# A change to a kernel

A Trainium2 kernel in raw Bass. Each change is traced through the code before it is run; then its result is given, and at the end why.

## The kernel

This version passes the check below. Parts that the changes do not touch are left out, as marked.

~~~python
from contextlib import ExitStack
import numpy as np
import concourse.bass as bass
import concourse.mybir as mybir
F32 = mybir.dt.float32
F32R = mybir.dt.float32r
ALU = mybir.AluOpType
ACT = mybir.ActivationFunctionType
X = mybir.AxisListType.X
P = 128
D = 256
KC = D // P
B = 2
# ... lines 14 to 21 left out
S = 64
SHIFT = 64
E = 3
RH = 512
MC = E * RH // P
# ... lines 27 to 37 left out
N_MOD = 38
# ... lines 39 to 41 left out
M_HB = 48
N_MC = 62
# ... lines 44 to 46 left out
C_COND = 118
N_COL = 122
# ... lines 49 to 57 left out
def build(nc, out, g):
    es = ExitStack()
    with es:
        base = (nc.sbuf_base + 63) // 64 * 64
        top = [base]
        def at(name, shape, dt, offset):
            return nc.alloc_sbuf_tensor_at(name, shape, dt, offset=offset)
        def keep(name, shape, dt=F32):
            size = int(np.prod(shape[1:])) * 4
            o = top[0]
            top[0] = o + (size + 31) // 32 * 32
            return at(name, shape, dt, o)
        def region(size):
            o = top[0]
            top[0] += size
            return o
        def sem(name):
            return es.enter_context(nc.semaphore(name))
        ident = keep("ident", [P, P])
# ... lines 77 to 82 left out
        sel3 = keep("sel3", [E, E, P])
        b2 = keep("b2", [E, D])
        vb2 = keep("vb2", [P, D])
        vb3 = keep("vb3", [P, D])
        rb = keep("rb", [P, E])
        colT = keep("colT", [P, N_COL])
        mod2 = keep("mod2", [P, B, N_MC])
        kT2 = keep("kT2", [P, 3, KC, B, S])
        v_ctx2 = keep("v_ctx2", [P, B, 3, HC, 32])
        kw2 = keep("kw2", [P, KC, B, S])
        N_VW = E * RH + D + E
        vw2 = keep("vw2", [S, B, N_VW])
        rc2 = keep("rc2", [P, B, E])
        mod = keep("mod", [P, N_MC])
        v_ctx = keep("v_ctx", [P, 3, HC, 32])
        kw = keep("kw", [P, KC, S])
        kT = keep("kT", [P, 3, KC, S])
        rc = keep("rc", [P, E])
        x = keep("x", [P, T, D])
        s_sel = at("s_sel", [P, 4, 4, P], F32, top[0])
        hT = keep("hT", [P, NB, KC, BLK])
        st = keep("st", [P, NB, TB, 6])
        mv = keep("mv", [P, NB, TB, 2])
        ve = keep("ve", [P, NB, TB])
        rstd = keep("rstd", [P, NB, TB])
        mx = keep("mx", [P, 2, H])
        mm = keep("mm", [P, 2, T])
        mh = keep("mh", [P, 2, T], F32R)
        fr = keep("fr", [P, 2, TB, 4])
        r1m = keep("r1m", [P, NB, TB])
        lg = keep("lg", [P, NB, TB, E])
        rm = keep("rm", [P, NB, TB])
        RA = region(40 * 1024 + 64)
        RC1 = region(34 * 1024)
        RC2 = region(24 * 1024)
        RF = region(48 * 1024)
        assert top[0] <= nc.sbuf_usable_end, (top[0], nc.sbuf_usable_end)
        K1 = 1024
        def weights(start, items):
            made, o = [], start
            for name, shape in items:
                made.append(at(name, shape, F32, o))
                o += (int(np.prod(shape[1:])) * 4 + 31) // 32 * 32
            return made, o
        (wq0, wp0, w1, wg1, wr, w2, wg2, wout, wv2, wqk2), e0 = weights(RA, [
            ("wq0", [P, KC, D]), ("wp0", [P, KC, D]), ("w1", [P, E, KC, RH]), ("wg1", [P, KC, D]),
            ("wr", [P, KC, E]), ("w2", [P, MC, D]), ("wg2", [P, KC, D]), ("wout", [P, KC, D]),
            ("wv2", [P, KC, D]), ("wqk2", [P, KC, 2 * D])])
        assert e0 <= RC1
        (wproj, wqc, wcp, wm1, wm2, wqkv3, wso, wq3, wco), e1 = weights(RC1, [
            ("wproj", [P, KC, D]), ("wqc", [P, KC, D]), ("wcp", [P, KC, D]), ("wm1", [P, KC, HID]),
            ("wm2", [P, NC_HID, D]), ("wqkv3", [P, KC, 3 * D]), ("wso", [P, KC, D]), ("wq3", [P, KC, D]),
            ("wco", [P, KC, D])])
# ... lines 136 to 152 stand in the diff
        oT = at("oT", [P, NB, KC, BLK], F32, RF + 8 * K1)
        ring = at("ring", [P, 4, BLK], F32, RF + 16 * K1)
        kblk = at("kblk", [P, KC, HC, S], F32, RF + 16 * K1)
        rs = at("rs", [P, BLK], F32, RF + 20 * K1)
        m8 = at("m8", [P, 2, H, TOPK], F32, RF + 22 * K1)
        prob = at("prob", [P, 2, 1024], F32, RF + 24 * K1)
        probT = at("probT", [P, 2, HC, P], F32, RF + 32 * K1)
        vx = at("vx", [P, HC, 64], F32, RF + 40 * K1)
        o_tok = at("o_tok", [P, 2, D], F32, RF + 42 * K1)
        wprobT = at("wprobT", [P, 2, HC, P], F32, RF + 32 * K1)
        wkblk = at("wkblk", [P, 2, HC, P], F32, RF + 40 * K1)
        vw = at("vw", [S, N_VW], F32, RC2)
        p1T = at("p1T", [S, NB, BLK], F32, RC2 + 8 * K1)
        gT = at("gT", [P, NB, KC, BLK], F32, RC2 + 12 * K1)
        g1 = [at("g1_0", [P, KC, BLK], F32, RC2 + 20 * K1), at("g1_1", [P, KC, BLK], F32, RF + 44 * K1)]
        p1 = at("p1", [P, NB, TB, S], F32, RF + 24 * K1)
        pT = at("pT", [E, NB, BLK], F32, RF + 26 * K1)
        p_bc = at("p_bc", [P, NB, E, BLK], F32, RF + 32 * K1)
        rT = [at("rT_0", [P, KC, BLK], F32, RF + 44 * K1), at("rT_1", [P, KC, BLK], F32, RC2 + 20 * K1)]
        qx = at("qx", [P, 4, L], F32R, RA)
        kx = at("kx", [P, 4, L], F32R, RA + 16 * K1)
        dense = [at(n, [P, L], F32R, o) for n, o in (("q_hi", RC2 + 8 * K1), ("q_lo", RA + 32 * K1),
                                                     ("k_hi", RC2), ("k_lo", RC2 + 4 * K1))]
        v2 = at("v2", [P, T, H * VS + HD], F32, RC2 + 12 * K1)
        pt = at("pt", [P, 8, L], F32, RF + 16 * K1)
        accS = at("accS", [P, 2, BLK], F32, RF + 8 * K1)
        mt = at("mt", [P, T, P], F32, RF + 12 * K1)
        gate3 = [at("gate3_0", [P, 4, BLK], F32, RA), at("gate3_1", [P, 4, BLK], F32, RF + 16 * K1)]
        up3 = [at("up3_0", [P, 4, BLK], F32, RA + 8 * K1), at("up3_1", [P, 4, BLK], F32, RF + 24 * K1)]
        taken = at("taken", [P, 2, H * S], F32, RA + 16 * K1)
        prob3 = at("prob3", [P, 3, H * S], F32, RA + 24 * K1)
# ... lines 184 to 194 stand in the diff
        ln_turned, hT_ready = sem("ln_turned"), sem("hT_ready")
        q_done, qT_ready = sem("q_done"), sem("qT_ready")
        kblk_ready, s_ready, s_read, p_exp, p_turned, pT_ready = (sem(n) for n in (
            "kblk_ready", "s_ready", "s_read", "p_exp", "p_turned", "pT_ready"))
        ts_ready, ts_read, top_marked, top_sub, top_exp, top_ready, tp_turned, tpT_ready, tpv_done, to_ready, to_turned, toT_ready = (sem(n) for n in (
            "ts_ready", "ts_read", "top_marked", "top_sub", "top_exp", "top_ready", "tp_turned", "tpT_ready", "tpv_done", "to_ready", "to_turned", "toT_ready"))
        pv_done, o_ready, o_turned, oT_ready = sem("pv_done"), sem("o_ready"), sem("o_turned"), sem("oT_ready")
        y_done, yT_ready, y_turned, x_final = sem("y_done"), sem("yT_ready"), sem("y_turned"), sem("x_final")
        p1s_done, p1_sub, p1_exp, p1_ready, p1_turned, p1T_ready = (sem(n) for n in (
            "p1s_done", "p1_sub", "p1_exp", "p1_ready", "p1_turned", "p1T_ready"))
        lg_done, lg_sub, lg_exp, lg_ready, lg_turned, pT_made = (sem(n) for n in (
            "lg_done", "lg_sub", "lg_exp", "lg_ready", "lg_turned", "pT_made"))
        g1_done, g1_ready, g2_done, gT_ready, pbc_done, pbc_ready = (sem(n) for n in (
            "g1_done", "g1_ready", "g2_done", "gT_ready", "pbc_done", "pbc_ready"))
        mt_clear, ot_turned, passed = sem("mt_clear"), sem("ot_turned"), sem("passed")
        h1_done, h1_act, h1_ready, w2_done, rT_ready = (sem(n) for n in (
            "h1_done", "h1_act", "h1_ready", "w2_done", "rT_ready"))
        h2_done, h2_ready, w22_done = sem("h2_done"), sem("h2_ready"), sem("w22_done")
        h3_done, h3_read, h3_ready, w32_done = sem("h3_done"), sem("h3_read"), sem("h3_ready"), sem("w32_done")
        v_done, v_ready, v2_clear = sem("v_done"), sem("v_ready"), sem("v2_clear")
        ring_ready, ring_read, spread_read, hi_ready = (sem(n) for n in ("ring_ready", "ring_read", "spread_read", "hi_ready"))
        st_ready, pt_ready, pv2_done, acc_read, mt_ready = (sem(n) for n in (
            "st_ready", "pt_ready", "pv2_done", "acc_read", "mt_ready"))
        qk3_done, qk3_ready, v3_done, v3_ready, v3_clear = (sem(n) for n in (
            "qk3_done", "qk3_ready", "v3_done", "v3_ready", "v3_clear"))
        wk_ready, ws_ready, ws_read, wp_exp, wp_turned, wpT_ready, wpv_done, wo_ready = (sem(n) for n in (
            "wk_ready", "ws_ready", "ws_read", "wp_exp", "wp_turned", "wpT_ready", "wpv_done", "wo_ready"))
# ... lines 222 to 238 stand in the diff
                n = a.shape[0] // P
                if name in ("L0_xcond_bkv", "L2_xcond_b_kvc", "L3_xcond_b_kv"):
# ... lines 241 to 249 stand in the diff
            sp.dma_start(s_sel[:, :, :, :], g["c_sel"]).then_inc(consts_ld, 16)
            sp.dma_start(k_aug[:, :], g["c_k_aug"]).then_inc(consts_ld, 16)
            sp.dma_start(sel3[:, :, :], g["c_sel3"]).then_inc(consts_ld, 16)
            for tile, name, a, z in ((vb2, "L2_xcond_b_qkv", 2 * D, 3 * D), (vb3, "L3_xcond_b_qkv", 2 * D, 3 * D),
                                     (rb, "L1_xcond_router_b", 0, E)):
                sp.dma_start(tile[:, :], g[name][a:z].unsqueeze(0).broadcast_to([P, z - a])).then_inc(consts_ld, 16)
            for i, name in enumerate(("L0_xcond_bkv", "L2_xcond_b_kvc", "L3_xcond_b_kv")):
                sp.dma_start(s_vb[:, i, :], g[name][D:2 * D].unsqueeze(0).broadcast_to([P, D])).then_inc(consts_ld, 16)
            sp.dma_start(b2[:, :], g["L1_xcond_e_b2"]).then_inc(consts_ld, 16)
            def load_ra():
                for tile, name in ((wq0, "L0_xcond_Wq"), (wp0, "L0_xcond_Wp"), (wg2, "L1_xcond_gate_w2"),
                                   (wout, "L1_xcond_out_w")):
                    sp.dma_start(tile[:, :, :], rows(g[name])).then_inc(ra_ld, 16)
                sp.dma_start(wqk2[:, :, :], rows(g["L2_xcond_W_qkv"][:, 0:2 * D])).then_inc(ra_ld, 16)
                sp.dma_start(wv2[:, :, :], rows(g["L2_xcond_W_qkv"][:, 2 * D:3 * D])).then_inc(ra_ld, 16)
                for e in range(E):
                    sp.dma_start(w1[:, e, :, :], rows(g["L1_xcond_e_w1"][e, 0:D, :])).then_inc(ra_ld, 16)
                sp.dma_start(wg1[:, :, :], rows(g["L1_xcond_gate_w1"][0:D, :])).then_inc(ra_ld, 16)
                sp.dma_start(wr[:, :, :], rows(g["L1_xcond_router_W"][0:D, :])).then_inc(ra_ld, 16)
                sp.dma_start(w2[:, :, :], g["L1_xcond_e_w2"].rearrange("e (k p) n -> p (e k) n", p=P)).then_inc(ra_ld, 16)
            load_ra()
            sp.sem_inc(out_stored, 1)
            with sp.Fori(0, B) as b:
                xb = g["x"][b, :, :]
                sp.wait_ge(out_stored, b * 64 + 1)
                sp.dma_start(x[:, 0:TB, :], xb[SHIFT:SHIFT + BLK, :].rearrange("(t p) d -> p t d", p=P)).then_inc(x_ld[0], 16)
                sp.dma_start(x[:, TB:T - 1, :], xb[SHIFT + BLK:L - SHIFT, :].rearrange("(t p) d -> p t d", p=P)).then_inc(x_ld[1], 16)
                sp.dma_start(x[0:SHIFT, T - 1, :], xb[L - SHIFT:L, :]).then_inc(x_ld[1], 16)
                sp.dma_start(x[SHIFT:P, T - 1, :], xb[0:SHIFT, :]).then_inc(x_ld[1], 16)
                sp.wait_ge(ring_read, b * N_SCORE + N_SCORE)
                sp.wait_ge(pv2_done, b * T * NP + T * NP)
                sp.dma_start(w3a[:, :, :], rows(g["L3_xcond_w_m1"])).then_inc(rc2_ld, 16)
                sp.dma_start(w3b[:, :, :], rows(g["L3_xcond_w_m2"])).then_inc(rc2_ld, 16)
                sp.wait_ge(w32_done, b * NB * NC_HID + NC_HID)
                load_ra()
                ob = out[b, :, :]
                sp.wait_ge(x_final, b * NB + 1)
                sp.dma_start(ob[SHIFT:SHIFT + BLK, :].rearrange("(t p) d -> p t d", p=P), x[:, 0:TB, :]).then_inc(out_stored, 16)
                sp.wait_ge(x_final, b * NB + 2)
                sp.dma_start(ob[SHIFT + BLK:L - SHIFT, :].rearrange("(t p) d -> p t d", p=P), x[:, TB:T - 1, :]).then_inc(out_stored, 16)
                sp.dma_start(ob[L - SHIFT:L, :], x[0:SHIFT, T - 1, :]).then_inc(out_stored, 16)
                sp.dma_start(ob[0:SHIFT, :], x[SHIFT:P, T - 1, :]).then_inc(out_stored, 16)
            sp.wait_ge(out_stored, B * 64 + 1)
            sp.wait_ge(ra_ld, (B + 1) * N_RA)
        @block.tensor
        def _(pe):
# ... lines 296 to 298 left out
                                    start=c == 0, stop=c == KC - 1)
                return ins
            def turn_block(k, src, bank=None):
                bank = 4 * k if bank is None else bank
                for c in range(KC):
# ... lines 304 to 310 stand in the diff
            for v in range(3):
# ... lines 312 to 345 stand in the diff
                    ins = pe.matmul(ps[:, bank, slot * P:(slot + 1) * P], w[:, c, m * P:(m + 1) * P], s_ctxT[:, v, c, :, 0, :],
                                    start=c == 0, stop=c == KC - 1)
                return ins
            for m in range(KC):
                key(0, m, s_kv0, m, 0)
                key(0, KC + m, s_kvc, m, 1)
                key(1, m, s_kv3, m, 2)
                key(1, KC + m, s_k1, m, 2)
                ins = key(2, m, s_v1, m, 2)
            ins.then_inc(set_pe, 1)
            pe.wait_ge(set_dve, 4)
            for i, (bank, w) in enumerate(((3, s_kv0), (6, s_kvc), (7, s_kv3))):
                for b in range(B):
                    for c in range(KC):
                        ins = pe.matmul(ps[:, bank, b * D:(b + 1) * D], s_ctxT[:, i, c, b, :, :].rearrange("p a s -> p (a s)"),
                                        w[:, c, D:2 * D], start=c == 0, stop=c == KC - 1)
            ins.then_inc(set_pe, 1)
            pe.wait_ge(set_dve, 5)
            for i in range(KC):
                for j in range(KC):
                    ins = pe.matmul(ps[:, 0, i * P:(i + 1) * P], s_wqT[:, j, i * P:(i + 1) * P], s_k1T[:, j, :], start=j == 0, stop=j == KC - 1)
            for b in range(B):
                for c in range(KC):
                    lhsT = s_vT[:, c, b * S:(b + 1) * S]
                    st_, sp_ = c == 0, c == KC - 1
                    pe.matmul(ps[0:S, 0, D + b * 4:D + b * 4 + E], lhsT, s_rev[:, c, :], start=st_, stop=sp_)
            for b in range(B):
                for c in range(KC):
                    lhsT = s_vT[:, c, b * S:(b + 1) * S]
                    pe.matmul(ps[0:S, 1, b * D:(b + 1) * D], lhsT, s_gev[:, c, :], start=c == 0, stop=c == KC - 1)
            pe.wait_ge(set_dve, 6)
            for b in range(B):
                for e in range(E):
                    for c in range(KC):
                        lhsT = s_vT[:, c, b * S:(b + 1) * S]
# ... lines 381 to 387 stand in the diff
                    turn_block(k, xhat, bank).then_inc(ln_turned, 1)
                def query(i, k, ln_i, w):
                    pe.wait_ge(hT_ready, b * (2 * N_LN + 2) + ln_i + k + 1)
                    linear(4 * k + 2, w, 0, hT[:, k])
                    linear(4 * k + 3, w, 1, hT[:, k]).then_inc(q_done, 1)
                def residual(i, k, turn, w=None, o_wait=None, src=oT, bank=None):
# ... lines 394 to 398 left out
                    else:
                        bank = 4 * k if bank is None else bank
                        pe.wait_ge(yT_ready, b * 2 * N_RES + 2 * i + k + 1)
                        for t in range(TB):
                            for c in range(KC):
                                ins = pe.transpose(ps[:, bank + t // 2, t % 2 * D + c * P:t % 2 * D + (c + 1) * P],
                                                   yT[:, k, c, t * P:(t + 1) * P], ident[:, :])
                        ins.then_inc(y_turned, 1)
                def context_attention(i):
# ... lines 408 to 419 left out
                    def turn(t):
# ... lines 421 to 423 left out
                        for j in range(HC):
                            ins = pe.transpose(ps[:, 4 + j // 4, j % 4 * P:(j % 4 + 1) * P], prob[:, t % 2, j * P:(j + 1) * P], ident[:, :])
# ... lines 426 to 435 left out
                    def turn_outputs(t):
# ... lines 437 to 439 left out
                        for c in range(KC):
                            ins = pe.transpose(ps[:, 7, t % 2 * D + c * P:t % 2 * D + (c + 1) * P], o_tok[:, t % 2, c * P:(c + 1) * P], ident[:, :])
# ... lines 442 to 548 left out
                def take(sem, n):
# ... lines 550 to 553 left out
                    read_by[place] = sem, n
# ... lines 555 to 605 left out
                def finish(p):
                    bank = take_dve()
                    pe.wait_ge(acc_read, b * NP + p + 1)
                    for j in range(TB):
                        ins = pe.transpose(ps[:, bank, j * P:(j + 1) * P], accS[:, p % 2, j * P:(j + 1) * P], ident[:, :])
# ... lines 611 to 641 left out
                        second = uses[1]
                    if u == 5 and p >= 1:
                        finish(p - 1)
                weigh_values(T * NP - 1)
                finish(NP - 1)
                assert uses == [N_RING, N_SCORE]
# ... lines 648 to 653 stand in the diff
                    residual(2, k, True)
                for k in range(NB):
                    ln(3, k)
                for k in range(NB):
                    query(1, k, 8, wqc)
                context_attention(1)
# ... lines 660 to 849 left out
                        residual(7, 0, True, bank=6)
                    if n >= NC_HID + 2:
                        down(n - 2)
                residual(7, 1, True, bank=0)
        @block.scalar
# ... lines 855 to 875 stand in the diff
                    ins = act.activation(s_crep[:, c, bb, :], colT[:, col:col + 1].broadcast_to([P, P]), ACT.Copy)
            ins.then_inc(set_act, 1)
            act.wait_ge(set_pe, 2)
            for v in (1, 2):
                for c in range(KC):
# ... lines 881 to 886 stand in the diff
                    act.activation(vw2[:, bb, e * RH:(e + 1) * RH], ps[0:S, 2 + bb * E + e, :], ACT.Copy)
                act.activation(vw2[:, bb, MC * P:MC * P + D], ps[0:S, 1, bb * D:(bb + 1) * D], ACT.Copy)
            act.wait_ge(set_dve, 7)
            for bb in range(B):
                ins = act.activation(vw2[:, bb, MC * P + D:MC * P + D + E], ps[0:S, 0, D + bb * 4:D + bb * 4 + E], ACT.Copy)
            ins.then_inc(set_act, 1)
            act.wait_ge(set_pe, 8)
            act.wait_ge(set_act, 4)
            act.wait_ge(set_dve, 7)
            for tile, name in ((wproj, "L2_xcond_W_proj"), (wqc, "L2_xcond_W_qc"), (wcp, "L2_xcond_W_cproj"),
                               (wm1, "L2_xcond_W_mlp1"), (wm2, "L2_xcond_W_mlp2"), (wqkv3, "L3_xcond_w_qkv"),
                               (wso, "L3_xcond_w_so"), (wq3, "L3_xcond_w_q"), (wco, "L3_xcond_w_co")):
                act.dma_start(tile[:, :, :], rows(g[name])).then_inc(rc1_ld, 16)
            with act.Fori(0, B) as b:
                act.wait_ge(begun, b + 1)
                def ln(i, k, cols, bank=None):
                    bank = 4 * k if bank is None else bank
                    act.wait_ge(ln_turned, b * 2 * N_LN + 2 * i + k + 1)
                    for c in range(KC):
                        if cols is None:
                            ins = act.activation(hT[:, k, c, :], ps[:, bank + c, :], ACT.Copy)
# ... lines 908 to 911 left out
                def query(i, k, col):
                    act.wait_ge(q_done, b * 2 * N_Q + 2 * i + k + 1)
                    for c in range(KC):
                        ins = affine(qT[:, k, c, :], ps[:, 4 * k + 2 + c, :], 1.0, colT[:, col + c:col + c + 1])
# ... lines 916 to 921 left out
                def context_attention(i):
# ... lines 923 to 926 left out
                    def copy(t):
# ... lines 928 to 930 left out
                        act.activation(probT[:, t % 2, :, :], ps[:, 4:6, :].rearrange("p a (j q) -> p (a j) q", q=P), ACT.Copy).then_inc(pT_ready, 1)
                    def outputs(t):
                        act.wait_ge(o_turned, u0 + t + 1)
                        act.activation(oT[:, t // TB, :, t % TB * P:(t % TB + 1) * P], ps[:, 7, t % 2 * D:(t % 2 + 1) * D].rearrange("p (c q) -> p c q", c=KC),
                                       ACT.Copy).then_inc(oT_ready, 1)
# ... lines 936 to 956 left out
                for k in range(NB):
                    act.wait_ge(p1_turned, b * NB + k + 1)
                    act.activation(p1T[:, k, :], ps[0:S, 4 * k, :], ACT.Copy).then_inc(p1T_ready, 1)
# ... lines 960 to 967 left out
                for k in range(NB):
                    act.wait_ge(lg_turned, b * NB + k + 1)
                    act.activation(pT[:, k, :], ps[0:E, 4 * k + 3, :], ACT.Copy).then_inc(pT_made, 1)
# ... lines 971 to 981 left out
                def routed(k):
                    act.wait_ge(w2_done, n0 + k * MC + MC)
# ... lines 984 to 986 left out
                for n in range(NB * MC):
# ... lines 988 to 991 left out
                    act.activation(ring[:, n % 4, :], ps[:, n % 4, :], ACT.Silu, bias=mod[:, M_HB + m:M_HB + m + 1]).then_inc(h1_act, 1)
# ... lines 993 to 1004 left out
                def high_parts(c, qk):
                    col = (C_BQ2, C_BK2)[qk] + c
                    affine(dense[2 * qk][:, :], place(), 1.0, colT[:, col:col + 1]).then_inc(hi_ready, 1)
                def spread(p, qk):
                    if qk == 0:
                        act.activation(qx[:, p % 4, :], place(), ACT.Copy).then_inc(spread_read, 1)
# ... lines 1011 to 1019 left out
                def outputs(p):
# ... lines 1021 to 1023 left out
                    act.activation(accS[:, p % 2, :], ps[:, 7, :], ACT.Copy).then_inc(acc_read, 1)
# ... lines 1025 to 1070 left out
                for n in range(NB * NC_HID):
# ... lines 1072 to 1075 left out
                    act.activation(ring[:, n % 4, :], ps[:, n % 4, :], ACT.Gelu_apprx_tanh, bias=colT[:, C_BM1 + m:C_BM1 + m + 1]).then_inc(h2_ready, 1)
# ... lines 1077 to 1092 left out
                def window_copy(u):
# ... lines 1094 to 1096 left out
                    act.activation(wprobT[:, u % 2, :, :], ps[:, 4:6, :].rearrange("p a (j q) -> p (a j) q", q=P), ACT.Copy).then_inc(wpT_ready, 1)
# ... lines 1098 to 1113 left out
                def top_copy(t):
# ... lines 1115 to 1117 left out
                    act.activation(prob3[:, t % 3, :], ps[:, 0:2, :].rearrange("p a n -> p (a n)"), ACT.Copy).then_inc(ts_read, 1)
# ... lines 1119 to 1121 left out
                def turned(t):
                    for half in range(2):
# ... lines 1124 to 1126 left out
                        act.activation(probT[:, t % 2, 4 * half:4 * half + 4, :], ps[:, 2 + half, :].rearrange("p (j q) -> p j q", q=P), ACT.Copy).then_inc(tpT_ready, 1)
                def outputs3(t):
                    act.wait_ge(to_turned, t0 + t + 1)
                    act.activation(oT[:, t // TB, :, t % TB * P:(t % TB + 1) * P], ps[:, 2, 0:D].rearrange("p (c q) -> p c q", c=KC), ACT.Copy).then_inc(toT_ready, 1)
# ... lines 1131 to 1133 left out
                def hidden(n):
# ... lines 1135 to 1141 left out
                    affine(up3[k][:, m % 4, :], ps[:, 5, :], 1.0, colT[:, col:col + 1]).then_inc(h3_read, 1)
# ... lines 1143 to 1187 left out
        @block.vector
        def _(dve):
            steps = [0]
            def link(ins):
                steps[0] += 1
                ins.then_inc(dve_step, 1)
                dve.wait_ge(dve_step, steps[0])
            dve.wait_ge(ctx_ld, 16)
            link(dve.bn_stats(s_st[:, 0:6], s_ctx[:, :]))
            link(dve.bn_aggr(s_st[:, 6:8], s_st[:, 0:6]))
            dve.tensor_scalar(s_st[:, 8:9], s_st[:, 7:8], EPS5, None, ALU.add)
            dve.tensor_scalar(s_st[:, 9:10], s_st[:, 7:8], EPS6, None, ALU.add).then_inc(ctx_var, 1)
            dve.wait_ge(ctx_rstd, 1)
            for v in range(2):
                dve.tensor_scalar(s_xh[:, v, :], s_ctx[:, :], s_st[:, 6:7], s_st[:, 10 + v:11 + v], ALU.subtract, ALU.mult)
# ... lines 1203 to 1215 stand in the diff
                o = M_BG + KC * i
                ins = dve.tensor_tensor(mod2[:, :, o:o + KC], mod2[:, :, m:m + KC],
                                        colT[:, o:o + KC].unsqueeze(1).broadcast_to([P, B, KC]), ALU.mult)
            link(ins)
            dve.wait_ge(set_pe, 2)
            for c in range(KC):
                for b in range(B):
                    for dup in range(2):
                        ins = dve.tensor_scalar(s_ctxT[:, 0, c, b, dup, :], ps[:, 1, c * P + b * S:c * P + (b + 1) * S],
# ... lines 1225 to 1234 stand in the diff
            for m in range(KC):
                for i, (bank, slot, col) in enumerate(((0, m, C_BK0), (0, KC + m, C_BKC), (1, m, C_BK3C))):
                    dve.tensor_scalar(kT2[:, i, m, :, :], ps[:, bank, slot * P:(slot + 1) * P].rearrange("p (b s) -> p b s", b=B),
                                      colT[:, col + m:col + m + 1], None, ALU.add)
                dve.tensor_copy(s_k1T[:, m, :], ps[:, 1, (KC + m) * P:(KC + m + 1) * P])
                ins = dve.tensor_copy(s_vT[:, m, :], ps[:, 2, m * P:(m + 1) * P])
            ins.then_inc(set_dve, 1)
            dve.wait_ge(set_pe, 7)
            for i, bank in enumerate((3, 6, 7)):
                for b in range(B):
                    for odd in range(2):
                        r = slice(S * odd, S * odd + S)
                        ins = dve.tensor_tensor(v_ctx2[r, b, i, :, HD * odd:HD * odd + HD],
                                                ps[r, bank, b * D:(b + 1) * D].rearrange("p (j c) -> p j c", c=2 * HD)[:, :, HD * odd:HD * odd + HD],
                                                s_vb[r, i, :].rearrange("p (j c) -> p j c", c=2 * HD)[:, :, HD * odd:HD * odd + HD], ALU.add)
            ins.then_inc(set_dve, 1)
            dve.wait_ge(set_pe, 8)
            dve.tensor_copy(kw2[:, :, :, :].rearrange("p i b s -> p i (b s)"), ps[:, 0, 0:KC * P].rearrange("p (i n) -> p i n", i=KC)).then_inc(set_dve, 1)
            dve.wait_ge(set_dve, 7)
            dve.wait_ge(set_act, 4)
            dve.wait_ge(dve_step, steps[0])
            with dve.Fori(0, B) as b:
                dve.sem_clear(dve_step)
                steps[0] = 0
                dve.tensor_copy(mod[:, :], mod2[:, b, :])
# ... lines 1260 to 1262 left out
                dve.tensor_copy(rc[:, :], rc2[:, b, :])
                dve.tensor_copy(vw[:, :], vw2[:, b, :]).then_inc(begun, 1)
                dve.wait_ge(begun, b + 1)
                def statistics(i, k):
                    for t in range(TB):
                        ins = dve.bn_stats(st[:, k, t, :], x[:, TB * k + t, :])
                    link(ins)
                    for t in range(TB):
                        ins = dve.bn_aggr(mv[:, k, t, :], st[:, k, t, :])
                    link(ins)
                    dve.tensor_scalar(ve[:, k, :], mv[:, k, :, 1], EPS5 if i < 2 else EPS6, None, ALU.add).then_inc(ve_ready, 1)
# ... lines 1274 to 1278 left out
                def residual(i, k, bank=None):
                    bank = 4 * k if bank is None else bank
                    dve.wait_ge(y_turned, b * 2 * N_RES + 2 * i + k + 1)
                    return dve.tensor_tensor(x[:, TB * k:TB * (k + 1), :].rearrange("p t d -> p (t d)"),
                                             x[:, TB * k:TB * (k + 1), :].rearrange("p t d -> p (t d)"),
                                             ps[:, bank:bank + 2, :].rearrange("p a n -> p (a n)"), ALU.add)
                def residual_norm(i):
                    link(residual(i, 0))
# ... lines 1287 to 1291 left out
                def build_keys(i):
# ... lines 1293 to 1296 left out
                    dve.tensor_copy(vx[:, :, 2 * HD:], ones_ctx[:, :].unsqueeze(1).broadcast_to([P, HC, 64 - 2 * HD])).then_inc(kblk_ready, 1)
                def outputs(t, bank, u0, done, turned, ready):
# ... lines 1299 to 1304 left out
                    dve.tensor_tensor(o_tok[:, t % 2, :].rearrange("p (j a d) -> p j a d", j=HC, a=2), o[:, :, 0:2 * HD].rearrange("p j (a d) -> p j a d", a=2),
                                      r.unsqueeze(3).broadcast_to([P, HC, 2, HD]), ALU.mult).then_inc(ready, 1)
                def context_attention(i):
# ... lines 1308 to 1310 left out
                    def centre(t):
# ... lines 1312 to 1315 left out
                        dve.tensor_tensor(prob[:, t % 2, :].rearrange("p (h s) -> p h s", s=S), heads(t),
                                          mx[:, t % 2, :].unsqueeze(2).broadcast_to([P, H, S]), ALU.subtract).then_inc(s_read, 1)
# ... lines 1318 to 1335 left out
                for k in range(NB):
# ... lines 1337 to 1339 left out
                    dve.tensor_tensor(p1[:, k, :, :], sc, r1m[:, k, :].unsqueeze(2).broadcast_to([P, TB, S]), ALU.subtract).then_inc(p1_sub, 1)
                for k in range(NB):
# ... lines 1342 to 1344 left out
                    dve.tensor_tensor(p1[:, k, :, :], p1[:, k, :, :], r1m[:, k, :].unsqueeze(2).broadcast_to([P, TB, S]), ALU.mult).then_inc(p1_ready, 1)
                for k in range(NB):
# ... lines 1347 to 1350 left out
                    dve.tensor_tensor(lg[:, k, :, :], lg[:, k, :, :], rm[:, k, :].unsqueeze(2).broadcast_to([P, TB, E]), ALU.subtract).then_inc(lg_sub, 1)
                for k in range(NB):
# ... lines 1353 to 1355 left out
                    dve.tensor_tensor(lg[:, k, :, :], lg[:, k, :, :], rm[:, k, :].unsqueeze(2).broadcast_to([P, TB, E]), ALU.mult).then_inc(lg_ready, 1)
                dve.wait_ge(pbc_ready, b * NB + NB)
                n0 = b * NB * MC
                for n in range(NB * MC):
                    dve.wait_ge(h1_act, n0 + n + 1)
                    dve.tensor_tensor(ring[:, n % 4, :], ring[:, n % 4, :], p_bc[:, n // MC, n % MC // 4, :], ALU.mult).then_inc(h1_ready, 1)
# ... lines 1362 to 1381 left out
                def low_parts(c, qk):
                    dve.wait_ge(hi_ready, b * 2 * KC + 2 * c + qk + 1)
                    col = (C_BQ2, C_BK2)[qk] + c
                    dve.scalar_tensor_tensor(dense[2 * qk + 1][:, :], place(), colT[:, col:col + 1], dense[2 * qk][:, :].bitcast(F32),
                                             ALU.add, ALU.subtract).then_inc(ring_read, 1)
# ... lines 1387 to 1396 left out
                def add_maxima(p):
                    dve.tensor_tensor(qx[:, p % 4, :], place(), qx[:, p % 4, :].bitcast(F32), ALU.add).then_inc(ring_read, 1)
# ... lines 1399 to 1449 left out
                def window_centre(u):
# ... lines 1451 to 1455 left out
                    dve.tensor_tensor(prob[:, u % 2, :].rearrange("p (h s) -> p h s", s=P), sc,
                                      mx[:, u % 2, 0:HC].unsqueeze(2).broadcast_to([P, HC, P]), ALU.subtract).then_inc(ws_read, 1)
# ... lines 1458 to 1511 left out
                def add(k, bank):
# ... lines 1513 to 1534 left out
                add(0, 6)
# ... lines 1536 to 1559 left out
                add(1, 2)
                times(7)
                normalise(7, 1)
                for n in range(NC_HID, 2 * NC_HID):
                    times(n)
                    if n == NC_HID + 1:
                        residual(7, 0, 6).then_inc(x_final, 1)
                residual(7, 1, 0).then_inc(x_final, 1)
# ... lines 1568 to 1573 stand in the diff
            pool.tensor_tensor(s_st[:, 10:12], s_st[:, 8:10], minus_half[:, 0:2], ALU.pow).then_inc(ctx_rstd, 1)
            with pool.Fori(0, B) as b:
                def ln(i, blocks=range(NB)):
                    for k in blocks:
                        pool.wait_ge(ve_ready, b * 2 * N_LN + 2 * i + k + 1)
                        pool.tensor_tensor(rstd[:, k, :], ve[:, k, :], minus_half[:, :], ALU.pow).then_inc(rstd_ready, 1)
# ... lines 1580 to 1598 left out
                for u in range(N_UNIT):
# ... lines 1600 to 1604 left out
                    pool.tensor_tensor(wkblk[:, u % 2, :, :], kT3[:, t // TB, c, t % TB * P:(t % TB + 1) * P].unsqueeze(1).broadcast_to([P, HC, P]),
                                       head_mask[:, :].unsqueeze(2).broadcast_to([P, HC, P]), ALU.mult).then_inc(wk_ready, 1)
                ln(6)
                t0 = b * T
                def centre(t):
                    pool.wait_ge(top_marked, t0 + t + 1)
                    sc = prob3[:, t % 3, :].rearrange("p (h s) -> p h s", s=S)
                    pool.tensor_tensor(sc, sc, m8[:, t % 2, :, 0].unsqueeze(2).broadcast_to([P, H, S]), ALU.subtract).then_inc(top_sub, 1)
# ... lines 1613 to 1652 left out
~~~

## The check

Each version is built for the chip and then run in the instruction-level simulator with its race detector on. The run must end, and the outputs must be finite and agree with the reference within bounds. A version can fail by a data race, a semaphore race, a deadlock, NaN or inf, wrong values, a read of memory that it has not written, or a refusal by the build. The simulator fills memory that was never written with NaN and refuses most reads of bytes that still belong to an earlier tile. The race detector takes semaphore waits and drains, with what follows from them, as order. Queue order serves between TensorE's matmuls and transposes, except in the row-tile case below; on another engine it does not order a compute instruction's write after an earlier compute instruction's read, whatever the distance. It also counts as data races, when nothing orders them, two engines on one PSUM bank and 32-partition quadrant, reads included; two matmuls from different row tiles of one tiling mode into one bank and quadrant; and two Pool instructions in which different Q7 cores both read or both write the same 16 partitions, the cores being counted from each operand's start partition. A wait on an engine's compute instruction covers its earlier compute instructions. Most reads of SBUF or PSUM bytes last written under another tensor's name are refused, padding included.

## Change 1, to the kernel above

~~~diff
--- before.py
+++ after.py
@@ -136,17 +136,20 @@
         assert e1 <= RC2
         (w3a, w3b), e2 = weights(RC2, [("w3a", [P, KC, 2 * HID]), ("w3b", [P, NC_HID, D])])
         assert e2 <= RF
-        (s_ss_q, s_ss_kv, s_mod, s_ada, s_kv0, s_q1, s_k1, s_v1, s_ev, s_an, s_gev, s_gan, s_rev, s_ran, s_kvc, s_kv3,
-         s_rows, s_ctx, s_xh, s_ctxT, s_k1T, s_wqT, s_vT, s_crep, s_vb, s_silu, s_st), e3 = weights(RC1, [
-             ("s_ss_q", [P, KC, 2 * D]), ("s_ss_kv", [P, KC, 2 * D]), ("s_mod", [P, KC, 6 * D]),
+        (s_mrow01, s_mrow2, s_ss_q, s_ss_kv, s_mod, s_ada, s_kv0, s_q1, s_k1, s_v1, s_ev, s_an, s_gev, s_gan, s_rev, s_ran, s_kvc, s_kv3,
+         s_rows, s_ctxT, s_k1T, s_wqT, s_vT, s_crep, s_vb, s_silu, s_cond, s_st), e3 = weights(RC1, [
+             ("s_mrow01", [P, 2, 512]), ("s_mrow2", [P, 512]), ("s_ss_q", [P, KC, 2 * D]), ("s_ss_kv", [P, KC, 2 * D]), ("s_mod", [P, KC, 6 * D]),
              ("s_ada", [P, KC, 9 * D]), ("s_kv0", [P, KC, 2 * D]), ("s_q1", [P, KC, D]), ("s_k1", [P, KC, D]),
              ("s_v1", [P, KC, D]), ("s_ev", [P, E, KC, RH]), ("s_an", [P, E, KC, RH]), ("s_gev", [P, KC, D]),
              ("s_gan", [P, KC, D]), ("s_rev", [P, KC, E]), ("s_ran", [P, KC, E]), ("s_kvc", [P, KC, 2 * D]),
-             ("s_kv3", [P, KC, 2 * D]), ("s_rows", [P, P]), ("s_ctx", [P, D]), ("s_xh", [P, 3, D]),
+             ("s_kv3", [P, KC, 2 * D]), ("s_rows", [P, P]),
              ("s_ctxT", [P, 3, KC, B, 2, S]), ("s_k1T", [P, KC, B * S]), ("s_wqT", [P, KC, D]),
-             ("s_vT", [P, KC, B * S]), ("s_crep", [P, KC, B, P]), ("s_vb", [P, 3, D]), ("s_silu", [P, B * KC]),
+             ("s_vT", [P, KC, B * S]), ("s_crep", [P, KC, B, P]), ("s_vb", [P, 3, D]), ("s_silu", [P, KC, 32]), ("s_cond", [P, KC, 32]),
              ("s_st", [P, 16])])
-        assert e3 <= top[0], (e3, top[0])
+        assert e3 <= nc.sbuf_usable_end, e3
+        s_ctx = at("s_ctx", [P, D], F32, RC1)
+        s_xh = at("s_xh", [P, 3, D], F32, RC1 + K1)
+        s_mrow = [s_mrow01[:, 0], s_mrow01[:, 1], s_mrow2, s_mrow01[:, 0]]
         xhat = at("xhat", [P, T, D], F32, RF)
         yT = at("yT", [P, NB, KC, BLK], F32, RF)
         qT = at("qT", [P, NB, KC, BLK], F32, RF + 8 * K1)
@@ -184,11 +187,12 @@
         v3 = at("v3", [P, T, H, 32], F32, RA)
         kT3 = at("kT3", [P, NB, KC, BLK], F32, RA + 16 * K1)
         ps = es.enter_context(nc.psum_tensor("ps", [P, 8, 512], F32))
-        consts_ld, rows_ld, ctx_ld = sem("consts_ld"), sem("rows_ld"), sem("ctx_ld")
+        consts_ld, ident_ld, rows_ld, ctx_ld = sem("consts_ld"), sem("ident_ld"), sem("rows_ld"), sem("ctx_ld")
         s_mod_ld, s_kv_ld, s_l1_ld, rc1_ld = sem("s_mod_ld"), sem("s_kv_ld"), sem("s_l1_ld"), sem("rc1_ld")
         ra_ld, rc2_ld, out_stored = sem("ra_ld"), sem("rc2_ld"), sem("out_stored")
         x_ld = [sem("x_ld0"), sem("x_ld1")]
         set_pe, set_act, set_dve, set_pool = sem("set_pe"), sem("set_act"), sem("set_dve"), sem("set_pool")
+        mrow_done, mrow_copied = sem("mrow_done"), sem("mrow_copied")
         dve_step, ctx_var, ctx_rstd = sem("dve_step"), sem("ctx_var"), sem("ctx_rstd")
         begun = sem("begun")
         ve_ready, rstd_ready, xhat_ready = sem("ve_ready"), sem("rstd_ready"), sem("xhat_ready")
@@ -222,17 +226,15 @@
         block = es.enter_context(nc.Block())
         def rows(a):
             return a.rearrange("(k p) n -> p k n", p=P)
-        @block.sync
-        def _(sp):
-            sp.dma_start(s_ctx[:, :], g["ctx_1024"].rearrange("b s d -> (b s) d")).then_inc(ctx_ld, 16)
-            sp.dma_start(ident[:, :], g["c_ident"]).then_inc(consts_ld, 16)
+        vectors = ("L0_xcond_bss_q", "L0_xcond_bss_kv", "L2_xcond_b_mod", "L3_xcond_b_ada", "L2_xcond_b_proj",
+                   "L2_xcond_b_mlp2", "L3_xcond_b_so", "L3_xcond_b_co", "L3_xcond_b_m2", "L1_xcond_e_b1",
+                   "L1_xcond_gate_b1", "L0_xcond_bq", "L0_xcond_bp", "L0_xcond_bkv", "L1_xcond_ln_gamma",
+                   "L1_xcond_ln_beta", "L1_xcond_gate_b2", "L1_xcond_out_b", "L2_xcond_b_qkv", "L2_xcond_b_qc",
+                   "L2_xcond_b_kvc", "L2_xcond_b_cproj", "L2_xcond_b_mlp1", "L3_xcond_b_qkv", "L3_xcond_b_q",
+                   "L3_xcond_b_kv", "L3_xcond_b_m1", "cond_1024")
+        def load_rows(eng, first, last):
             r = 0
-            for name in ("L0_xcond_bss_q", "L0_xcond_bss_kv", "L2_xcond_b_mod", "L3_xcond_b_ada", "L2_xcond_b_proj",
-                         "L2_xcond_b_mlp2", "L3_xcond_b_so", "L3_xcond_b_co", "L3_xcond_b_m2", "L1_xcond_e_b1",
-                         "L1_xcond_gate_b1", "L0_xcond_bq", "L0_xcond_bp", "L0_xcond_bkv", "L1_xcond_ln_gamma",
-                         "L1_xcond_ln_beta", "L1_xcond_gate_b2", "L1_xcond_out_b", "L2_xcond_b_qkv", "L2_xcond_b_qc",
-                         "L2_xcond_b_kvc", "L2_xcond_b_cproj", "L2_xcond_b_mlp1", "L3_xcond_b_qkv", "L3_xcond_b_q",
-                         "L3_xcond_b_kv", "L3_xcond_b_m1", "cond_1024"):
+            for i, name in enumerate(vectors):
                 a = g[name]
                 if len(a.shape) == 2:
                     a = a.rearrange("e n -> (e n)")
@@ -241,9 +243,23 @@
                     n = KC
                 if name in ("L2_xcond_b_qkv", "L3_xcond_b_qkv"):
                     n = 2 * KC
-                sp.dma_start(s_rows[r:r + n, :], a[0:n * P].rearrange("(n p) -> n p", p=P)).then_inc(rows_ld, 16)
+                if first <= i < last:
+                    eng.dma_start(s_rows[r:r + n, :], a[0:n * P].rearrange("(n p) -> n p", p=P)).then_inc(rows_ld, 16)
                 r += n
             assert r == N_COL
+        @block.sync
+        def _(sp):
+            sp.dma_start(s_ctx[:, :], g["ctx_1024"].rearrange("b s d -> (b s) d")).then_inc(ctx_ld, 16)
+            sp.dma_start(ident[:, :], g["c_ident"]).then_inc(ident_ld, 16)
+            load_rows(sp, 0, 16)
+            for tile, name in ((s_q1, "L1_xcond_Wq"), (s_k1, "L1_xcond_Wk"), (s_v1, "L1_xcond_Wv")):
+                sp.dma_start(tile[:, :, :], rows(g[name])).then_inc(s_l1_ld, 16)
+            for e in range(E):
+                sp.dma_start(s_ev[:, e, :, :], rows(g["L1_xcond_e_w1"][e, D:2 * D, :])).then_inc(s_l1_ld, 16)
+                sp.dma_start(s_an[:, e, :, :], rows(g["L1_xcond_e_w1"][e, 2 * D:3 * D, :])).then_inc(s_l1_ld, 16)
+            for tile, name, part in ((s_gev, "L1_xcond_gate_w1", 1), (s_gan, "L1_xcond_gate_w1", 2),
+                                     (s_rev, "L1_xcond_router_W", 1), (s_ran, "L1_xcond_router_W", 2)):
+                sp.dma_start(tile[:, :, :], rows(g[name][part * D:(part + 1) * D, :])).then_inc(s_l1_ld, 16)
             sp.dma_start(head_mask[:, :], g["c_head_mask"]).then_inc(consts_ld, 16)
             sp.dma_start(ones_ctx[:, :], g["c_ones_ctx"]).then_inc(consts_ld, 16)
             sp.dma_start(ones_win[:, :, :], g["c_ones_win"]).then_inc(consts_ld, 16)
@@ -304,7 +320,7 @@
                     for t in range(TB):
                         ins = pe.transpose(ps[:, bank + c, t * P:(t + 1) * P], src[:, TB * k + t, c * P:(c + 1) * P], ident[:, :])
                 return ins
-            pe.wait_ge(consts_ld, 14 * 16)
+            pe.wait_ge(ident_ld, 16)
             pe.wait_ge(rows_ld, 28 * 16)
             pe.transpose(ps[:, 0, 0:N_COL], s_rows[0:N_COL, :], ident[0:N_COL, 0:N_COL]).then_inc(set_pe, 1)
             pe.wait_ge(set_dve, 1)
@@ -312,34 +328,42 @@
                 for c in range(KC):
                     ins = pe.transpose(ps[:, 1 + v, c * P:(c + 1) * P], s_xh[:, v, c * P:(c + 1) * P], ident[:, :])
             ins.then_inc(set_pe, 1)
+            def as_rows(bank, w512, cond):
+                for c in range(KC):
+                    for i, w in enumerate(w512):
+                        ins = pe.matmul(ps[32 * i:32 * i + 32, bank, 0:w.shape[2]], cond[:, c, :], w[:, c, :], start=c == 0, stop=c == KC - 1)
+                ins.then_inc(mrow_done, 1)
+            def as_columns(bank, r, w512):
+                for q in range(4):
+                    n = 32 * sum(w.shape[2] > P * q for w in w512)
+                    ins = pe.transpose(ps[:, bank, q * P:q * P + n], s_mrow[r][0:n, q * P:(q + 1) * P], ident[0:n, 0:n])
+                return ins
             pe.wait_ge(s_mod_ld, 4 * 16)
             pe.wait_ge(set_act, 1)
-            silu = s_silu[:, :].rearrange("p (b c) -> p c b", c=KC)
-            n = 0
-            for w, chunks in ((s_ss_q, 4), (s_ss_kv, 4), (s_mod, 12), (s_ada, 18)):
-                for m in range(chunks):
-                    for c in range(KC):
-                        ins = pe.matmul(ps[:, 4, n * B:(n + 1) * B], w[:, c, m * P:(m + 1) * P], silu[:, c, :],
-                                        start=c == 0, stop=c == KC - 1)
-                    n += 1
+            lots = [w[:, :, o:min(o + 512, w.shape[2])] for w in (s_ss_q, s_ss_kv, s_mod, s_ada) for o in range(0, w.shape[2], 512)]
+            lots = [lots[0:4], lots[4:8], lots[8:]]
+            for r in range(3):
+                as_rows(4 + r, lots[r], s_silu)
+            for r in range(3):
+                pe.wait_ge(mrow_copied, r + 1)
+                ins = as_columns(4 + r, r, lots[r])
             ins.then_inc(set_pe, 1)
             pe.wait_ge(s_l1_ld, 13 * 16)
             pe.wait_ge(set_act, 2)
-            cond = colT[:, C_COND:C_COND + B * KC].rearrange("p (b c) -> p c b", c=KC)
-            for m in range(MC + KC):
-                for c in range(KC):
-                    w = s_an[:, m // 4, c, m % 4 * P:(m % 4 + 1) * P] if m < MC else s_gan[:, c, (m - MC) * P:(m - MC + 1) * P]
-                    ins = pe.matmul(ps[:, 5, m * B:(m + 1) * B], w, cond[:, c, :], start=c == 0, stop=c == KC - 1)
+            anchor = [s_an[:, e] for e in range(E)] + [s_gan]
+            as_rows(7, anchor, s_cond)
+            pe.wait_ge(mrow_copied, 4)
+            as_columns(7, 3, anchor)
             for b in range(B):
                 for c in range(KC):
-                    ins = pe.matmul(ps[:, 5, 64 + b * 4:64 + b * 4 + E], s_crep[:, c, b, :], s_ran[:, c, :], start=c == 0, stop=c == KC - 1)
+                    ins = pe.matmul(ps[:, 7, 480 + b * 4:480 + b * 4 + E], s_crep[:, c, b, :], s_ran[:, c, :], start=c == 0, stop=c == KC - 1)
             ins.then_inc(set_pe, 1)
+            pe.wait_ge(set_dve, 3)
             for i in range(KC):
                 for j in range(KC):
                     ins = pe.transpose(ps[:, 6, (j * KC + i) * P:(j * KC + i + 1) * P], s_q1[:, i, j * P:(j + 1) * P], ident[:, :])
             ins.then_inc(set_pe, 1)
             pe.wait_ge(s_kv_ld, 3 * 16)
-            pe.wait_ge(set_dve, 3)
             pe.wait_ge(set_act, 3)
             def key(bank, slot, w, m, v):
                 for c in range(KC):
@@ -381,7 +405,6 @@
                         ins = pe.matmul(ps[0:S, 2 + b * E + e, :], lhsT, s_ev[:, e, c, :], start=c == 0, stop=c == KC - 1)
             ins.then_inc(set_pe, 1)
             pe.wait_ge(set_dve, 7)
-            pe.wait_ge(rc1_ld, 9 * 16)
             with pe.Fori(0, B) as b:
                 def ln(i, k, bank=None):
                     pe.wait_ge(xhat_ready, b * 2 * N_LN + 2 * i + k + 1)
@@ -648,6 +671,7 @@
                 for k in range(NB):
                     pe.wait_ge(ring_read, b * N_SCORE + N_SCORE)
                     turn_block(k, xhat).then_inc(ot_turned, 1)
+                pe.wait_ge(rc1_ld, 9 * 16)
                 for k in range(NB):
                     residual(2, k, False, wproj, (hT_ready, b * (2 * N_LN + 2) + 6 + k + 1), hT)
                 for k in range(NB):
@@ -855,21 +879,17 @@
         def _(act):
             def affine(dst, src, scale, bias):
                 return act.activation(dst, src, ACT.Identity, bias=bias, scale=scale)
+            load_rows(act, 16, len(vectors))
             for tile, name in ((s_ss_q, "L0_xcond_Wss_q"), (s_ss_kv, "L0_xcond_Wss_kv"), (s_mod, "L2_xcond_W_mod"),
                                (s_ada, "L3_xcond_w_ada")):
                 act.dma_start(tile[:, :, :], rows(g[name])).then_inc(s_mod_ld, 16)
             for tile, name in ((s_kv0, "L0_xcond_Wkv"), (s_kvc, "L2_xcond_W_kvc"), (s_kv3, "L3_xcond_w_kv")):
                 act.dma_start(tile[:, :, :], rows(g[name])).then_inc(s_kv_ld, 16)
-            for tile, name in ((s_q1, "L1_xcond_Wq"), (s_k1, "L1_xcond_Wk"), (s_v1, "L1_xcond_Wv")):
-                act.dma_start(tile[:, :, :], rows(g[name])).then_inc(s_l1_ld, 16)
-            for e in range(E):
-                act.dma_start(s_ev[:, e, :, :], rows(g["L1_xcond_e_w1"][e, D:2 * D, :])).then_inc(s_l1_ld, 16)
-                act.dma_start(s_an[:, e, :, :], rows(g["L1_xcond_e_w1"][e, 2 * D:3 * D, :])).then_inc(s_l1_ld, 16)
-            for tile, name, part in ((s_gev, "L1_xcond_gate_w1", 1), (s_gan, "L1_xcond_gate_w1", 2),
-                                     (s_rev, "L1_xcond_router_W", 1), (s_ran, "L1_xcond_router_W", 2)):
-                act.dma_start(tile[:, :, :], rows(g[name][part * D:(part + 1) * D, :])).then_inc(s_l1_ld, 16)
             act.wait_ge(set_dve, 2)
-            act.activation(s_silu[:, :], colT[:, C_COND:C_COND + B * KC], ACT.Silu).then_inc(set_act, 1)
+            act.wait_ge(set_pool, 1)
+            cond = colT[:, C_COND:C_COND + B * KC].rearrange("p (b c) -> p c b", c=KC)
+            act.activation(s_silu[:, :, 0:B], cond, ACT.Silu).then_inc(set_act, 1)
+            act.activation(s_cond[:, :, 0:B], cond, ACT.Copy)
             for bb in range(B):
                 for c in range(KC):
                     col = C_COND + bb * KC + c
@@ -881,6 +901,11 @@
                     for dup in range(2):
                         ins = act.activation(s_ctxT[:, v, c, :, dup, :], ps[:, 1 + v, c * P:(c + 1) * P].rearrange("p (b s) -> p b s", b=B), ACT.Copy)
             ins.then_inc(set_act, 1)
+            for r, parts in enumerate((((P, 0, 512),), ((P, 0, 512),), ((64, 0, 256), (32, 256, 512)), ((P, 0, 256), (96, 256, 512)))):
+                act.wait_ge(mrow_done, r + 1)
+                for n, o, z in parts:
+                    ins = act.activation(s_mrow[r][0:n, o:z], ps[0:n, 4 + r, o:z], ACT.Copy)
+                ins.then_inc(mrow_copied, 1)
             act.wait_ge(set_pe, 8)
             for bb in range(B):
                 for e in range(E):
@@ -1203,13 +1228,21 @@
             dve.tensor_copy(s_xh[:, 2, :], s_ctx[:, :]).then_inc(set_dve, 1)
             dve.wait_ge(set_pe, 1)
             dve.tensor_copy(colT[:, :], ps[:, 0, 0:N_COL]).then_inc(set_dve, 1)
-            dve.wait_ge(consts_ld, 14 * 16)
+            dve.wait_ge(consts_ld, 13 * 16)
             dve.tensor_copy(sel[:, :, :, :], s_sel[:, :, :, :])
             link(dve.memset(v_ctx2[:, :, :, :, :], 0.0))
             dve.wait_ge(set_dve, 2)
             dve.wait_ge(set_pe, 3)
-            link(dve.tensor_tensor(mod2[:, :, 0:N_MOD], ps[:, 4, 0:N_MOD * B].rearrange("p (n b) -> p b n", b=B),
-                                   colT[:, 0:N_MOD].unsqueeze(1).broadcast_to([P, B, N_MOD]), ALU.add))
+            def plus_biases(first, bank, lot, lots, chunks):
+                n = lots * chunks
+                rows = ps[:, bank, :].rearrange("p (q i s) -> p s i q", q=4, i=4)
+                return dve.tensor_tensor(mod2[:, :, first:first + n].rearrange("p b (i q) -> p b i q", q=chunks),
+                                         rows[:, 0:B, lot:lot + lots, 0:chunks],
+                                         colT[:, first:first + n].rearrange("p (i q) -> p i q", q=chunks).unsqueeze(1).broadcast_to([P, B, lots, chunks]), ALU.add)
+            plus_biases(0, 4, 0, 4, 4)
+            plus_biases(16, 5, 0, 4, 4)
+            plus_biases(32, 6, 0, 1, 4)
+            link(plus_biases(36, 6, 1, 1, 2))
             for m in SCALES:
                 ins = dve.tensor_scalar(mod2[:, :, m:m + KC], mod2[:, :, m:m + KC], 1.0, None, ALU.add)
             for i, m in enumerate(GATED):
@@ -1225,10 +1258,10 @@
                                                 mod2[:, b, M_SC_KV + c:M_SC_KV + c + 1], mod2[:, b, M_SH_KV + c:M_SH_KV + c + 1], ALU.mult, ALU.add)
             ins.then_inc(set_dve, 1)
             dve.wait_ge(set_pe, 4)
-            dve.tensor_tensor(mod2[:, :, M_HB:N_MC], ps[:, 5, 0:(N_MC - M_HB) * B].rearrange("p (n b) -> p b n", b=B),
-                              colT[:, M_HB:N_MC].unsqueeze(1).broadcast_to([P, B, N_MC - M_HB]), ALU.add)
+            plus_biases(M_HB, 7, 0, E, RH // P)
+            plus_biases(M_HB + MC, 7, E, 1, KC)
             for b in range(B):
-                dve.tensor_tensor(rc2[:, b, :], ps[:, 5, 64 + 4 * b:64 + 4 * b + E], rb[:, :], ALU.add)
+                dve.tensor_tensor(rc2[:, b, :], ps[:, 7, 480 + 4 * b:480 + 4 * b + E], rb[:, :], ALU.add)
             dve.wait_ge(set_pe, 5)
             dve.tensor_copy(s_wqT[:, :, :].rearrange("p j i -> p (j i)"), ps[:, 6, :]).then_inc(set_dve, 1)
             dve.wait_ge(set_pe, 6)
@@ -1568,6 +1601,8 @@
                 dve.wait_ge(x_final, b * NB + NB)
         @block.gpsimd
         def _(pool):
+            pool.memset(s_silu[:, :, :], 0.0)
+            pool.memset(s_cond[:, :, :], 0.0)
             pool.memset(minus_half[:, :], -0.5).then_inc(set_pool, 1)
             pool.wait_ge(set_pool, 1)
             pool.wait_ge(ctx_var, 1)
~~~

### Trace

1. The hunks in order.
- Allocation: adds `s_mrow01`, `s_mrow2` and `s_cond`; widens `s_silu` to [P, KC, 32]; lays `s_ctx` and `s_xh` over `s_mrow01`; the limit on `e3` becomes `nc.sbuf_usable_end`.
- Semaphores: `ident_ld`, `mrow_done`, `mrow_copied`.
- Row loads are split between SP (0..15) and ACT (16..27); the `s_l1_ld` loads move to SP.
- PE: waits for `ident_ld`; modulation goes through `as_rows`/`as_columns` in banks 4 to 7; `set_dve` 3 is waited earlier; the `rc1_ld` wait moves into the loop before `residual(2)`.
- ACT: zero-padded silu and cond, plus a row copy loop.
- DVE: `consts_ld` 13, `plus_biases`, and `rc2` from bank 7 column 480.
- Pool: two memsets.

2. Space. Scratch bytes from RC1: `s_mrow01` 4096 and `s_mrow2` 2048 (6144); modulation weights 4096+4096+12288+18432 (45056); `s_kv0` 4096, q1/k1/v1 6144 (55296); ev and an 24576 (79872); gev, gan 4096, rev, ran 64 (84032); kvc, kv3 8192 (92224); rows 512, ctxT 6144, k1T 1024, wqT 2048, vT 1024, crep 2048, vb 3072 (108096); silu 256, cond 256, st 64 (108672). RC1+RC2+RF is 106 KiB, or 108544. So `s_st` and the tail of `s_cond` lie up to 128 bytes beyond `top[0]`. No loop tensor owns those bytes. Does that pass `nc.sbuf_usable_end`? The visible keeps come to about 53472 and the regions to 149568, in all 203040. `sel`, which copies the shape of `s_sel`, adds 8192, giving 211232. The rest of lines 77 to 82 and the base are left out, and 208 KiB is 212992. The total cannot be completed; only a slack under 128 bytes would refuse. A small open risk remains.

3. Aliasing of `s_ctx` and `s_xh` with `s_mrow01`. `s_ctx` takes RC1..+1K and `s_xh` +1K..+4K; `s_mrow01` covers the same 4 KiB. Can ACT write a row while `s_xh` is still read? DVE finishes with `s_ctx` at `set_dve` 1, PE waits for it, transposes `s_xh`, and increments `set_pe` to 2. ACT has `act.wait_ge(set_pe, 2)` before its row loop. Closed. `s_mrow2` shares no bytes with `s_ctx` or `s_xh`.

4. Row loads. `vectors` has 28 names; SP issues 16 and ACT 12, and PE waits for 28*16, the full total, which no subset can reach. `r` advances for skipped names too, so rows stay placed and `assert r == N_COL` holds. `s_l1_ld`: 3+6+4 = 13, matching 13*16. `consts_ld`: head_mask, ones_ctx, ones_win, s_sel, k_aug, sel3, three tiles, three s_vb, b2 = 13. PE no longer waits on consts itself; the `set_dve` 3 it awaits follows DVE's `dve.wait_ge(consts_ld, 13 * 16)`, so sel3, b2 and the rest are covered.

5. Padding. Are columns 2..31 of `s_silu` defined when PE reads 32? Pool's memsets precede `minus_half`, whose increment makes `set_pool` 1; ACT waits for 1, writes columns 0:B, and increments `set_act`. PE waits for `set_act` 1. `s_cond` is covered by `set_act` 2, a later ACT instruction. Order of b and c: row b*KC+c, rearranged to (c b), indexed `cond[:, c, :]`. Correct. Both memsets start at partition 0, so each core keeps its own partitions.

6. `as_rows`. Lots: ss_q 1, ss_kv 1, mod 3, ada 5 (the last 256 wide), total 10: 4, 4, 2. For r=0: c=0 writes quadrants 0..3 of bank 4 with start, then c=1 adds. Does one group's start clear another's bits? Outputs start at 0, 32, 64, 96 with 32 rows; the Trainium skill's PSUM page makes the zero region bank × quadrant, and says groups in different quadrants of one bank are independent. The contraction is 128 rows throughout, so there is a single row tile. Each output is at most 512 fp32 columns, one bank. The TensorE page names 32-aligned output positions up to 96 as column tiles. Legal.

7. ACT copies. r=0: `mrow_done` 1, whole bank 4. r=1: bank 5. r=2: bank 6, 64 rows of 0:256 and 32 rows of 256:512; lot 1 filled only 0:256 of rows 32..63, so nothing unwritten is read. r=3: bank 7, 128 rows of 0:256 and 96 of 256:512, matching three 512-wide lots and `s_gan`. r=3 overwrites `s_mrow01[:, 0]`: `mrow_done` 4 comes from PE after `as_columns(4, 0, …)`, so the earlier reads are done.

8. `as_columns`. r=2: n = 64, 64, 32, 32, inside what was copied. r=3: n = 128, 128, 96, 96; the last output is columns 384..479, and the crep sums at 480..482 and 484..486 do not overlap it. PE overwrites each bank only after `mrow_copied` r+1, so ACT is out of it. The row tile starts at 0 in all.

9. Deadlock question. ACT reaches its row loop after `set_pe` 2, which needs nothing from the loop. PE issues three row lots, waits for copies 1..3, raises `set_pe` 3, then does lot four, which needs the `s_l1_ld` loads and `set_act` 2; ACT then copies row 4. DVE raises `set_dve` 3 after `set_pe` 3, and PE awaits it only after `set_pe` 4. No cycle.

10. `plus_biases`. Column q*128+32*i+s becomes [P, s, i, q]; s is the batch, chunk i*4+q. Calls cover 0..15, 16..31, 32..35, 36..37: N_MOD 38. From M_HB: 12 chunks at 48..59, then 2 at 60..61, ending at N_MC 62. Operands have three free dimensions, only one from PSUM. `link` on the last call covers the earlier three before `SCALES` reads `mod2`.

11. Bank reuse. The `s_q1` transposes write bank 6, which DVE reads in `plus_biases`; the new `set_dve` 3 wait precedes them. DVE reads bank 7 while PE fills bank 6: different banks. Bank 7's next writer waits for `set_dve` 4, incremented after the `rc2` reads. Banks 4 and 5 are rewritten only after `set_dve` 6. Closed.

12. Removed `rc1_ld` wait. It also implied `set_act` 4, so could PE write banks that ACT still reads for `vw2`? `ln` waits for `xhat_ready`; DVE waits for `set_act` 4 and increments `begun` before its loop work. The lines producing `xhat_ready` are left out, but the statistics chain starts with DVE's `ve_ready` after that wait. Weight uses: `wq0`, `wp0` and layer 1 are in RA; the first printed RC1 operand, `wproj`, follows the new wait. ACT's DMAs wait for `set_pe` 8, so no scratch read remains, and loop tensors do not occupy RC1.

13. Weighing. The riskiest access is ACT's row write over `s_ctx`/`s_xh`, closed by `act.wait_ge(set_pe, 2)`; next is PE's bank 6 reuse, closed by the moved `set_dve` 3 wait. The only open item is the 128 bytes above `top[0]`. The forecast is a pass.

Verdict before the run: it passes the check (chance of passing: 85 in 100).

### Result

The version passed the check.

## Why change 1 passed

A near version failed with a data race:

~~~text
RaceCondition: Single-core race (core 0)
WRITE(s_mrow_75) without proper synchronization with prior op WRITE(wq0_88) that updates ra_ld to 16, but this WRITE only waited on ra_ld >= 0. The prior op is SDMA packets on HWDGE queue of SP (qSPDynamicHW) engines 0,1,2,3,4,5,6,7,8,9,10,11,12,13,14,15 (#44 on engine 0).
Prior Instruction I-226 :  SP DMACopy out=[dt.float32@wq0_88_set:[[512, 128], [256, 2], [1, 256]]] in=[dt.float32@in_L0_xcond_Wq_dram_set:[[256, 128], [32768, 2], [1, 256]]] queue=qSPDynamicHW mode=Copy oob_is_err=True cce_op=AluOpType.bypass single_packet=False ant_dge_precooked=True  update:S[ra_ld]+=16
[cut]
~~~

From that version to this one:

~~~diff
--- before.py
+++ after.py
@@ -101,5 +101,4 @@
         x = keep("x", [P, T, D])
         s_sel = at("s_sel", [P, 4, 4, P], F32, top[0])
-        s_mrow = at("s_mrow", [P, 4, 512], F32, top[0] + 8 * 1024)
         hT = keep("hT", [P, NB, KC, BLK])
         st = keep("st", [P, NB, TB, 6])
@@ -138,15 +137,18 @@
         (w3a, w3b), e2 = weights(RC2, [("w3a", [P, KC, 2 * HID]), ("w3b", [P, NC_HID, D])])
         assert e2 <= RF
-        (s_ss_q, s_ss_kv, s_mod, s_ada, s_kv0, s_q1, s_k1, s_v1, s_ev, s_an, s_gev, s_gan, s_rev, s_ran, s_kvc, s_kv3,
-         s_rows, s_ctx, s_xh, s_ctxT, s_k1T, s_wqT, s_vT, s_crep, s_vb, s_silu, s_cond, s_st), e3 = weights(RC1, [
-             ("s_ss_q", [P, KC, 2 * D]), ("s_ss_kv", [P, KC, 2 * D]), ("s_mod", [P, KC, 6 * D]),
+        (s_mrow01, s_mrow2, s_ss_q, s_ss_kv, s_mod, s_ada, s_kv0, s_q1, s_k1, s_v1, s_ev, s_an, s_gev, s_gan, s_rev, s_ran, s_kvc, s_kv3,
+         s_rows, s_ctxT, s_k1T, s_wqT, s_vT, s_crep, s_vb, s_silu, s_cond, s_st), e3 = weights(RC1, [
+             ("s_mrow01", [P, 2, 512]), ("s_mrow2", [P, 512]), ("s_ss_q", [P, KC, 2 * D]), ("s_ss_kv", [P, KC, 2 * D]), ("s_mod", [P, KC, 6 * D]),
              ("s_ada", [P, KC, 9 * D]), ("s_kv0", [P, KC, 2 * D]), ("s_q1", [P, KC, D]), ("s_k1", [P, KC, D]),
              ("s_v1", [P, KC, D]), ("s_ev", [P, E, KC, RH]), ("s_an", [P, E, KC, RH]), ("s_gev", [P, KC, D]),
              ("s_gan", [P, KC, D]), ("s_rev", [P, KC, E]), ("s_ran", [P, KC, E]), ("s_kvc", [P, KC, 2 * D]),
-             ("s_kv3", [P, KC, 2 * D]), ("s_rows", [P, P]), ("s_ctx", [P, D]), ("s_xh", [P, 3, D]),
+             ("s_kv3", [P, KC, 2 * D]), ("s_rows", [P, P]),
              ("s_ctxT", [P, 3, KC, B, 2, S]), ("s_k1T", [P, KC, B * S]), ("s_wqT", [P, KC, D]),
              ("s_vT", [P, KC, B * S]), ("s_crep", [P, KC, B, P]), ("s_vb", [P, 3, D]), ("s_silu", [P, KC, 32]), ("s_cond", [P, KC, 32]),
              ("s_st", [P, 16])])
-        assert e3 <= top[0], (e3, top[0])
+        assert e3 <= nc.sbuf_usable_end, e3
+        s_ctx = at("s_ctx", [P, D], F32, RC1)
+        s_xh = at("s_xh", [P, 3, D], F32, RC1 + K1)
+        s_mrow = [s_mrow01[:, 0], s_mrow01[:, 1], s_mrow2, s_mrow01[:, 0]]
         xhat = at("xhat", [P, T, D], F32, RF)
         yT = at("yT", [P, NB, KC, BLK], F32, RF)
@@ -335,5 +337,5 @@
                 for q in range(4):
                     n = 32 * sum(w.shape[2] > P * q for w in w512)
-                    ins = pe.transpose(ps[:, bank, q * P:q * P + n], s_mrow[0:n, r, q * P:(q + 1) * P], ident[0:n, 0:n])
+                    ins = pe.transpose(ps[:, bank, q * P:q * P + n], s_mrow[r][0:n, q * P:(q + 1) * P], ident[0:n, 0:n])
                 return ins
             pe.wait_ge(s_mod_ld, 4 * 16)
@@ -903,5 +905,5 @@
                 act.wait_ge(mrow_done, r + 1)
                 for n, o, z in parts:
-                    ins = act.activation(s_mrow[0:n, r, o:z], ps[0:n, 4 + r, o:z], ACT.Copy)
+                    ins = act.activation(s_mrow[r][0:n, o:z], ps[0:n, 4 + r, o:z], ACT.Copy)
                 ins.then_inc(mrow_copied, 1)
             act.wait_ge(set_pe, 8)
~~~

The place most likely to break was where the four modulation row tiles live. In the near version `s_mrow = at("s_mrow", [P, 4, 512], F32, top[0] + 8 * 1024)` put 8192 bytes per partition over tensors allocated after it. The message names the pair: a write to `s_mrow` and SP's DMA write of `wq0`, the first item in RA, whose `ra_ld` increment the writer never waited for. `load_ra()` is issued before the batch loop and runs during setup, so that RA overlap had no order.

The passing version moves the rows to the head of RC1 as `s_mrow01` and `s_mrow2`, away from RA. The RC1 weights are loaded by ACT only after `act.wait_ge(set_pe, 8)`, when the row transposes are done.

The new overlap, `s_ctx` and `s_xh` under `s_mrow01`, is ordered: DVE's last `s_xh` write raises `set_dve`, PE transposes after `pe.wait_ge(set_dve, 1)`, and ACT passes `act.wait_ge(set_pe, 2)` before its first row copy. The second use of `s_mrow01[:, 0]` waits for `mrow_done` 4, which PE raises after reading the first. The rule is the check's: when two engines, or an engine and a DMA, access the same bytes and one of the accesses is a write, semaphore waits or drains, with what follows from them, must order the two.

On a chip. No chip run of this version is shown, and a pass in the simulator leaves that open.

The trace in hindsight. Step 3 decided it, with step 7 for the reused row. Step 12's "loop tensors do not occupy RC1" is true of the 34 KiB of RC1 on the printed lines, but it leaves out the rest of the scratch: `vw`, `w3a` and others start at RC2, and the scratch list of 108672 bytes runs from RC1 across RC2 and RF, so loop tensors such as `xhat` at RF do overlie scratch; DVE writes `vw`, and with that write raises `begun`, only after `dve.wait_ge(set_act, 4)`; the lines that write `xhat` are left out. Step 2 left its sum open because keeps are left out; the pass settles that both space assertions held. Step 12's `xhat_ready` chain also rests on left-out lines.

To carry over. When a scratch tile is moved onto bytes shared with other tensors, check every DMA already in flight to those bytes as well as the engine accesses, and find the wait that orders each.
